# Graph attention layer with per-destination softmax over typed nodes and edges

A Trainium2 kernel in raw Bass, and a series of changes to it. Each change is traced through the code, then its result is given.

The kernel walks 125 chunks of 25 edges per partition, in 25 iterations over 5 buffer sets `u`. For each chunk the Pool gathers rows of `table_dram` into `gath[u]`, while the PE forms the remaining rows by one-hot products (`select`), the destination scores, the message products in `ps_msg` and the sign counts in `ps_signs`. The Vector engine adds messages, runs a running maximum into `mrun` and a weighted scan from `keep` and `terms` into `sums`; the Scalar engine takes the exponentials and signs, and sends `rows[u]` to `rows_dram`. Counting semaphores order the engines, many of them started at one so that `count(n)` is n + 1. After the loop, runs that cross partitions are joined and each node's last row becomes the output.

## The inputs

The reference program's inputs, by name, type and shape:

~~~text
x: float32 [12500, 32]
src: int32 [400000]
dst: int32 [400000]
edge_attr_16: float32 [400000, 16]
edge_type_8: int32 [400000]
node_type_4: int32 [12500]
L0_gnn_hetero_w: float32 [4, 32, 32]
L0_gnn_hetero_b: float32 [4, 32]
L0_gnn_edge_type_emb: float32 [8, 16]
L0_gnn_edge_attr_w: float32 [16, 16]
L0_gnn_att_w: float32 [96, 1]
L0_gnn_lin_w: float32 [48, 32]
~~~

## The kernel

This version passes the check below. Parts that the changes do not touch are left out, as marked.

~~~python
import concourse.bass as bass
from concourse import mybir
from contextlib import ExitStack
N_NODES = 12500
N_EDGES = 400000
F_IN = 32
F_EDGE = 16
N_NODE_TYPES = 4
N_EDGE_TYPES = 8
SLOPE = 0.2
P = 128
EPP = N_EDGES // P
NPP = -(-N_NODES // P)
N_PAD = P * NPP
T = 25
CHUNKS = EPP // T
U = 5
ITERS = CHUNKS // U
BLOCK = 5
BPC = T // BLOCK
N_BLOCKS = N_EDGES // BLOCK
NO_ROWS = 10
DIGITS = (98, 4, 4, 8, 8)
DIGIT_AT = (0, 98, 102, 106, 114)
KD = sum(DIGITS)
LO = 128
PICK_T = 4
PICKS = -(-T // PICK_T)
TS = (4, 3, 4, 3, 4)
TS_BEFORE = (0, 4, 7, 11, 14)
TS_ITER = sum(TS)
TSM = max(TS)
SEL = CHUNKS * TSM
G = 5
TG = T // G
YW = F_IN + 2
NG = 7
GN = NPP // NG
VW = F_IN + 1
RW = F_IN + 3
META = 2 * T + 1
BIG = 3.0e38
OUT_OF = -float(2 ** 126)
ROUND = 12582912.0
N7 = 7
NODE_ITERS = NPP // N7
WARM_UP = 14
MB = N7 * N_NODE_TYPES
def gnn_kernel(nc, x, meta, dst_rows, dst_tmajor, type_tmajor, sel_src, row_edges, row_last, edge_attr_t, node_type,
               hetero_wT, hetero_bT, edge_type_emb, edge_attr_w, att_w, lin_w, out):
    fp32, bf16, i32 = mybir.dt.float32, mybir.dt.bfloat16, mybir.dt.int32
    ALU, ACT, AX = mybir.AluOpType, mybir.ActivationFunctionType, mybir.AxisListType
    ds = bass.ds
    table_dram = nc.dram_tensor("table_dram", (N_PAD, YW), fp32, kind="Internal").ap()
    digit_dram = nc.dram_tensor("digit_dram", (len(DIGITS), CHUNKS, T * P), bf16, kind="Internal").ap()
    score_dram = nc.dram_tensor("score_dram", (N_PAD,), fp32, kind="Internal").ap()
    sel_code_dram = nc.dram_tensor("sel_code_dram", (CHUNKS, TSM * P), mybir.dt.float16, kind="Internal").ap()
    rows_dram = nc.dram_tensor("rows_dram", (N_EDGES + N_PAD * BLOCK, RW), fp32, kind="Internal").ap()
# ... lines 59 to 63 left out
    with ctx:
        def sb(name, shape, dt=fp32):
            return ctx.enter_context(nc.sbuf_tensor(name, shape, dt))
        def sem(name):
            return ctx.enter_context(nc.semaphore(name))
# ... lines 69 to 96 left out
        table = node_buf[:, 0:NPP * YW].rearrange("p (n f) -> p n f", f=YW)
        def in_node_buf(at, shape, parts=P):
            size = shape[0] * shape[1]
            return node_buf[0:parts, at:at + size].rearrange("p (a b) -> p a b", b=shape[1])
# ... lines 101 to 119 left out
        dst_f = sb("dst_f", [P, EPP])
        hi_f = sb("hi_f", [P, EPP])
        dst_i = hi_f[:].bitcast(i32)
        meta_sb = [sb(f"meta{u}", [P, META], i32) for u in range(U)]
        attr_sb = [sb(f"attr{u}", [G * F_EDGE, TG * P]) for u in range(U)]
        hib_sb = [sb(f"hib{u}", [P, T * P], bf16) for u in range(U)]
        gath = [sb(f"gath{u}", [P, T, YW]) for u in range(U)]
        rows = [sb(f"rows{u}", [P, T, RW]) for u in range(U)]
        onehot = sb("onehot", [P, T * P], bf16)
        digit_i = node_buf[:, 0:EPP].bitcast(i32)
        digit_b = [onehot[:, 0:EPP], *(b[:, 0:EPP] for b in hib_sb[1:])]
        type_i = h[:].rearrange("p n f -> p (n f)")[:, 0:EPP].bitcast(i32)
        eae_s = in_node_buf(0, [2, TG * P // 2], G * F_EDGE)
        eae = in_node_buf(TG * P, [2, TG * P // 2], G * F_EDGE)
        dstc = [sb(f"dstc{u}", [P, T + 1]) for u in range(U)]
        hic = [sb(f"hic{u}", [P, BPC]) for u in range(U)]
        loc = [sb(f"loc{u}", [P, BPC]) for u in range(U)]
        sign_hi = hi_f[:, 0:BPC * P // 2].bitcast(bf16).rearrange("p (t m) -> p t m", m=P)
        sign_lo = hi_f[:, BPC * P // 2:BPC * (P + NPP) // 2].bitcast(bf16).rearrange("p (t m) -> p t m", m=NPP)
        pen = sb("pen", [P, T])
        dscore = sb("dscore", [P, T])
        msg = in_node_buf(2 * TG * P, [T, VW])
        alpha = sb("alpha", [P, T])
        mrun = sb("mrun", [P, T + 1])
        args = sb("args", [P, 2, T])
        wts = sb("wts", [P, 2, T])
        terms = in_node_buf(2 * TG * P + T * VW, [VW, T + 1])
        keep = sb("keep", [P, VW, T + 1])
        sums = sb("sums", [P, VW, T + 1])
        sel_code = sb("sel_code", [P, SEL], mybir.dt.float16)
        sel_node = sb("sel_node", [P, SEL])
        code_sb = [dst_f[:, (NG + u) * (TSM * P // 2):(NG + u + 1) * (TSM * P // 2)].bitcast(mybir.dt.float16)
                   for u in range(U)]
        sel_onehot = dst_f[:, 0:NG * TSM * P // 2].bitcast(bf16).rearrange("p (g e) -> p g e", g=NG)
        sel_mask = sb("sel_mask", [P, TSM, GN])
        sel_prod = h[:].rearrange("p n f -> p (n f)")[:, T * NPP:T * NPP + VW * GN].rearrange("p (f n) -> p f n", n=GN)
        table_group = [table[:, g * GN:(g + 1) * GN, 0:VW].rearrange("p n f -> p f n") for g in range(NG)]
        part_rest = [b[:].rearrange("p a b -> p (a b)")[:, 0:VW * GN].rearrange("p (f n) -> p f n", n=GN)
                     for b in (*rows, *hm)]
        def part_of(k, g):
            return parts[:, k, g, :].rearrange("p (f n) -> p f n", n=GN)
        last_in_buf = [(buf.rearrange("p (n j f) -> p n j f", j=BLOCK, f=RW), n) for buf, n in (
            *((b[:].bitcast(fp32)[:, 0:9 * BLOCK * RW], 9) for b in hib_sb),
            (dst_f[:, 0:17 * BLOCK * RW], 17), (hi_f[:, 0:17 * BLOCK * RW], 17),
            (node_buf[:, 0:19 * BLOCK * RW], 19))][::-1]
        last_at = [sum(n for _, n in last_in_buf[0:k]) for k in range(len(last_in_buf) + 1)]
        is_node = hm[0][:].rearrange("p a b -> p (a b)")[:, 0:NPP * (BLOCK + 1)].rearrange("p (n j) -> p n j", j=BLOCK + 1)
        is_last = hm[1][:].rearrange("p a b -> p (a b)")[:, 0:NPP * BLOCK].rearrange("p (n j) -> p n j", j=BLOCK)
        no_rows = gath[0][:].rearrange("p a b -> p (a b)")[:, 0:NO_ROWS * RW].rearrange("p (n f) -> p n f", f=RW)
        sel_tmp = [h[:].rearrange("p n f -> p (n f)")[:, k * 2 * SEL:(k + 1) * 2 * SEL] for k in range(3)]
        differ = sb("differ", [P, P], bf16)
        sign_sums = sb("sign_sums", [P, NPP])
        sign_parts = sb("sign_parts", [P, 3, NPP], bf16)
# ... lines 173 to 178 left out
        head = sb("head", [P, 8])
        head_idx = sb("head_idx", [P, 2], i32)
        own = sb("own", [P, RW])
        tails = sb("tails", [P, RW])
        contrib = sb("contrib", [P, P])
        mtail = sb("mtail", [P, P])
        wtail = sb("wtail", [P, P])
        wtailT = sb("wtailT", [P, P])
        fix = sb("fix", [P, 4])
        joined = sb("joined", [P, RW])
        scale = sb("scale", [P, 2, NPP])
        falls = sb("falls", [P, 2])
        unsorted = sb("unsorted", [P, 1])
        unsorted_i = sb("unsorted_i", [P, 1], i32)
        before_me = sb("before_me", [P, P])
        tile_rows = sb("tile_rows", [P, RW])
        next_row = sb("next_row", [P, 2])
        mg = sb("mg", [P, 8])
        merge_idx = sb("merge_idx", [P, 2], i32)
        def bank(name, n=1):
            return ctx.enter_context(nc.psum_tensor(name, [P, n, 512], fp32))
        ps_attr = bank("ps_attr", 2)
        ps_msg = bank("ps_msg", 2)
        ps_pick = bank("ps_pick", 2)
        ps_misc = bank("ps_misc", 2)
        ps_sel = ps_misc
        ps_signs = ps_msg[:, 1, 2 * G * VW:2 * G * VW + NPP]
        ps_hmT = [ps_attr, ps_pick]
        weights_in = sem("weights_in")
        zeroed = sem("zeroed")
        diag_in = sem("diag_in")
        x_in = sem("x_in")
        dst_in = sem("dst_in")
        consts = sem("consts")
        dve_step = sem("dve_step")
        signs_ready = sem("signs_ready")
        signs_mm = sem("signs_mm")
        signs_summed = sem("signs_summed")
        places_ready = sem("places_ready")
        sign_parts_ready = sem("sign_parts_ready")
        differ_mm = sem("differ_mm")
        node_w_mm = sem("node_w_mm")
        node_w_sb = sem("node_w_sb")
        node_b7_ready = sem("node_b7_ready")
        maskT_sb = sem("maskT_sb")
        head_counted = sem("head_counted")
        var_ready = sem("var_ready")
        dev_ready = sem("dev_ready")
        zeros_ready = sem("zeros_ready")
        hm_ready = sem("hm_ready")
        hmT_mm = sem("hmT_mm")
        hmT_sb = sem("hmT_sb")
        tab_mm = sem("tab_mm")
# ... lines 232 to 250 left out
        sel_read = sem("sel_read")
        gather_turns = sem("gather_turns")
        meta_in = [sem(f"meta_in{u}") for u in range(U)]
        attr_in = [sem(f"attr_in{u}") for u in range(U)]
        hib_in = [sem(f"hib_in{u}") for u in range(U)]
        gathered = [sem(f"gathered{u}") for u in range(U)]
        stored = [sem(f"stored{u}") for u in range(U)]
        attr_mm = sem("attr_mm")
        eae_scaled = sem("eae_scaled")
        eae_ready = sem("eae_ready")
        msg_mm = sem("msg_mm")
        msg_added = sem("msg_added")
        onehot_ready = sem("onehot_ready")
        pick_mm = sem("pick_mm")
# ... lines 265 to 267 left out
        keep_ready = sem("keep_ready")
        sums_ready = sem("sums_ready")
        rows_sums = sem("rows_sums")
        head_idx_ready = sem("head_idx_ready")
# ... lines 272 to 305 left out
        out_done = sem("out_done")
        def count(n):
            return n + 1
        def selected(i, u):
            return i * TS_ITER + TS_BEFORE[u]
        def start_at_one(eng, *sems):
            for s in sems:
                eng.sem_inc(s, 1)
        def is_unsorted(eng):
            eng.wait_ge(unsorted_ready, 1)
            return eng.value_load(unsorted_i[0:1, 0:1], min_val=0, max_val=1)
        block = ctx.enter_context(nc.Block())
        @block.sync
        def _(sp):
            def load_hib(c, u):
                for k, (n, at) in enumerate(zip(DIGITS, DIGIT_AT)):
                    sp.dma_start(hib_sb[u][at:at + n, :], digit_dram[k, ds(c, 1), :].rearrange("a e -> (a e)")
                                 .partition_broadcast(n)).then_inc(hib_in[u], 16)
            def load_code(c, u):
                sp.dma_start(code_sb[u], sel_code_dram[ds(c, 1), :].rearrange("a e -> (a e)")
                             .partition_broadcast(P)).then_inc(code_in[u], 16)
            def load_attr(c, u):
                sp.dma_start(attr_sb[u][:], edge_attr_t[:, ds(c, 1), :].rearrange("k a m -> k (a m)")).then_inc(
                    attr_in[u], 16)
# ... lines 330 to 374 left out
            with sp.Fori(1, ITERS) as i:
                for u in range(U):
                    sp.wait_ge(sums_ready, count(i * U + u + 1 - U))
                    sp.dma_start(meta_sb[u][:], meta[:, ds(i * U + u, 1), :].rearrange("p a m -> p (a m)")).then_inc(
                        meta_in[u], 16)
# ... lines 380 to 384 left out
            flag = is_unsorted(sp)
            sp.wait_ge(sel_mm, count(ITERS * TS_ITER))
            sp.dma_start(x_sb, x).then_inc(x_in, 16)
            with sp.If(flag < 1):
                sp.dma_start(tails[:], rows_pm[:, EPP - 1, :]).then_inc(tails_in, 16)
                sp.wait_ge(tails_in, 16)
            with sp.If(flag >= 1):
                sp.wait_ge(node_rows_out, 16)
                with sp.Fori(0, EPP) as t:
# ... lines 394 to 396 left out
                    sp.wait_ge(merge_row_ready, t + 1)
                    sp.sem_inc(sp_turns, 1)
            for k in range(len(last_in_buf)):
                n = slice(last_at[k], last_at[k + 1])
                sp.wait_ge(out_ready, k + 1)
                sp.dma_start(out[:, n, :], h[:, n, :]).then_inc(out_done, 16)
            sp.wait_ge(out_done, 16 * len(last_in_buf))
            sp.wait_ge(table_out, 16)
        @block.gpsimd
        def _(pool):
            nc.gpsimd.memset(attr_w[:], 0.0).then_inc(zeroed, 1)
            nc.gpsimd.memset(msg_w[:], 0.0).then_inc(zeroed, 1)
            nc.gpsimd.memset(ident[:], 0.0).then_inc(consts, 1)
            pool.wait_ge(consts, 1)
            nc.gpsimd.affine_select(out=ident[:], in_=ident[:], compare_op=ALU.not_equal, fill=1.0, base=0,
                                    pattern=[[-1, P]], channel_multiplier=1).then_inc(consts, 1)
            for tile, base, step, mult in ((part, 0, 0, 1), (free98, 0, 1, 0), (free128, 0, 1, 0),
                                           (node_id, 0, 1, NPP), (types8, 0, 1, 0),
                                           (group_row, 0, -N_NODE_TYPES, 1),
                                           (part_group, 0, P, 1)):
                nc.gpsimd.iota(tile[:], [[step, tile.shape[1]]], base=base, channel_multiplier=mult,
                               allow_small_or_imprecise_dtypes=True).then_inc(consts, 1)
            for k, pattern in enumerate(([[1, 4], [0, 32]], [[0, 4], [1, 4], [0, 8]], [[0, 16], [1, 8]])):
                nc.gpsimd.iota(lo_digit[k][:], pattern, base=0, channel_multiplier=0,
                               allow_small_or_imprecise_dtypes=True).then_inc(consts, 1)
            pool.wait_ge(table_out, 16)
            pool.wait_ge(node_rows_out, 16)
            with pool.Fori(0, ITERS) as i:
                for u in range(U):
                    pool.wait_ge(meta_in[u], (i + 1) * 16)
                    pool.sem_inc(gather_turns, 1)
                    for t in range(T - TS[u]):
                        nc.gpsimd.indirect_dma_start(
                            gath[u][:, t, :], None, table_dram,
                            bass.IndirectOffsetOnAxis(ap=meta_sb[u][:, t:t + 1], axis=0)).then_inc(gathered[u], 16)
            for u in range(U):
                pool.wait_ge(stored[u], 16 * ITERS + 1)
            flag = is_unsorted(pool)
            with pool.If(flag < 1):
                pool.wait_ge(head_idx_ready, 1)
                nc.gpsimd.indirect_dma_start(own[:], None, rows_dram,
                                             bass.IndirectOffsetOnAxis(ap=head_idx[:, 0:1], axis=0)).then_inc(own_in, 16)
                pool.wait_ge(joined_ready, 1)
                nc.gpsimd.indirect_dma_start(rows_dram, bass.IndirectOffsetOnAxis(ap=head_idx[:, 1:2], axis=0),
                                             joined[:], None, bounds_check=N_EDGES - 1, oob_is_err=False).then_inc(
                    joined_out, 16)
                pool.wait_ge(joined_out, 16)
            with pool.If(flag >= 1):
                pool.wait_ge(node_rows_out, 16)
                with pool.Fori(0, EPP) as t:
                    pool.wait_ge(merge_idx_ready, t + 1)
                    pool.sem_inc(gather_turns, 1)
                    nc.gpsimd.indirect_dma_start(
                        own[:], None, rows_dram,
                        bass.IndirectOffsetOnAxis(ap=merge_idx[:, 0:1], axis=0)).then_inc(node_in, 16)
                    pool.wait_ge(merge_row_ready, t + 1)
                    pool.sem_inc(gather_turns, 1)
                    nc.gpsimd.indirect_dma_start(
                        rows_dram, bass.IndirectOffsetOnAxis(ap=merge_idx[:, 1:2], axis=0), joined[:], None,
                        bounds_check=N_EDGES + N_PAD * BLOCK - 1, oob_is_err=False).then_inc(merge_out, 16)
                    pool.wait_ge(merge_out, t * 16 + 16)
                    pool.sem_inc(gather_turns, 1)
            pool.wait_ge(pos_ready, 1)
            for k, (buf, w) in enumerate(last_in_buf):
                for n in range(w):
# ... lines 462 to 466 left out
        def _(act):
# ... lines 468 to 498 left out
            def scale_attr(c):
                act.wait_ge(attr_mm, c + 1)
                act.wait_ge(eae_ready, count(c))
                nc.scalar.mul(eae_s, ps_attr[0:G * F_EDGE, :, 0:TG * P // 2], SLOPE).then_inc(eae_scaled, 1)
            def chunk(i, u, final):
                c = i * U + u
                act.wait_ge(places_ready, c + 1)
                act.wait_ge(signs_mm, count(c))
                for t in range(BPC):
                    nc.scalar.activation(sign_hi[:, t, :], half128[:], ACT.Sign, bias=hic[u][:, t:t + 1],
# ... lines 509 to 517 left out
                act.wait_ge(exp_done, c + 1)
                act.wait_ge(sums_ready, count(c))
                nc.scalar.copy(keep[:, :, 1:T + 1], wts[:, 1:2, :].broadcast_to([P, VW, T])).then_inc(
                    keep_ready, 1)
                if not final:
                    scale_attr(c + 1)
                act.wait_ge(sums_ready, count(c + 1))
                nc.scalar.copy(rows[u][:, :, 0:VW], sums[:, :, 1:T + 1].rearrange("p f t -> p t f")).then_inc(
                    rows_sums, 1)
                act.wait_ge(rows_sums, count(c + 1))
                act.dma_start(rows_pm[:, ds(c * T, T), :], rows[u][:]).then_inc(stored[u], 16)
            scale_attr(0)
# ... lines 530 to 545 left out
        def _(pe):
            pe.sem_inc(tab_mm, 2)
            start_at_one(pe, pick_mm, msg_mm, sel_mm, signs_mm)
            pe.wait_ge(weights_in, 9 * 16)
# ... lines 550 to 556 left out
            def transposes(n, k):
                pe.wait_ge(hm_ready, n + 1)
                if not isinstance(n, int) or n:
                    pe.wait_ge(hmT_sb, n)
                    pe.wait_ge(maskT_sb, n)
                nc.tensor.transpose(ps_msg[0:MB, k, 0:P], hmask[k][:], ident[:])
                for j in range(N7):
                    last = nc.tensor.transpose(ps_hmT[k][:, j // 4, j % 4 * P:(j % 4 + 1) * P], hm[k][:, j, :],
                                               ident[:])
                last.then_inc(hmT_mm, 1)
            def products(n, k):
                pe.wait_ge(hmT_sb, count(n + 1))
                pe.wait_ge(maskT_sb, count(n + 1))
                pe.wait_ge(tab_sb, n + 1)
                nc.tensor.matmul(ps_misc[:, k, 0:N7 * YW], maskT[k][:], node_b7[:].rearrange("p a b -> p (a b)"),
                                 start=True, stop=False)
                for j in range(N7):
                    last = nc.tensor.matmul(ps_misc[:, k, j * YW:(j + 1) * YW], hmT[k][:, j * P:(j + 1) * P],
                                            node_w[:], start=False, stop=(j == N7 - 1))
                last.then_inc(tab_mm, 1)
# ... lines 577 to 594 left out
            pe.wait_ge(diag_in, 3 * G * 16)
            def select(i, u, j):
                pe.wait_ge(sel_onehot_ready if j else sel_first_ready, i * U + u + 1)
                pe.wait_ge(sel_read, count(selected(i, u) + (j - 1 if j > 1 else 0)))
                for g in range(NG):
                    for k in range(3):
                        last = nc.tensor.matmul(ps_sel[:, j % 2, 0:VW * GN], sel_onehot[:, g, j * P:(j + 1) * P],
                                                parts[:, k, g, :], start=(g == 0 and k == 0),
                                                stop=(g == NG - 1 and k == 2))
                last.then_inc(sel_mm, 1)
            def dst_scores(c, g):
                pe.wait_ge(onehot_ready, c + 1)
                pe.wait_ge(picked, count(c * PICKS + (g - 1 if g else 0)))
                for t in range(g * PICK_T, min(T, (g + 1) * PICK_T)):
                    j = t - g * PICK_T
                    for k in range(3):
                        last = nc.tensor.matmul(ps_pick[:, g % 2, j * LO:(j + 1) * LO],
                                                onehot[0:KD, t * P:(t + 1) * P], s_dst[0:KD, k, :],
                                                start=(k == 0), stop=(k == 2))
                last.then_inc(pick_mm, 1)
            def attr_product(i, u):
                pe.wait_ge(attr_in[u], (i + 1) * 16)
                for b in range(2):
                    last = nc.tensor.matmul(ps_attr[0:G * F_EDGE, b, 0:TG * P // 2], attr_w[:],
                                            attr_sb[u][:, b * (TG * P // 2):(b + 1) * (TG * P // 2)],
                                            start=True, stop=True)
                last.then_inc(attr_mm, 1)
            def chunk(i, u, final):
                c = i * U + u
                after = (i if u < U - 1 else i + 1, (u + 1) % U)
                dst_scores(c, 0)
                dst_scores(c, 1)
                if not final:
                    select(*after, 0)
                dst_scores(c, 2)
                dst_scores(c, 3)
                pe.wait_ge(eae_ready, count(c + 1))
                if not final:
                    attr_product(*after)
                pe.wait_ge(msg_added, count(c))
                pe.wait_ge(signs_summed, count(c + 1))
                eae_flat = eae.rearrange("k a b -> k (a b)")
                for g in range(TG):
                    last = nc.tensor.matmul(ps_msg[:, g // 3, g % 3 * G * VW:(g % 3 + 1) * G * VW],
                                            eae_flat[:, g * P:(g + 1) * P], msg_w[:], start=True, stop=True)
                last.then_inc(msg_mm, 1)
                for g in range(4, PICKS):
                    dst_scores(c, g)
                if not final:
                    select(*after, 1)
                    select(*after, 2)
                pe.wait_ge(signs_ready, c + 1)
                pe.wait_ge(msg_added, count(c + 1))
                for t in range(BPC):
                    last = nc.tensor.matmul(ps_signs, sign_hi[:, t, :], sign_lo[:, t, :], start=(t == 0),
                                            stop=(t == BPC - 1))
                last.then_inc(signs_mm, 1)
                if not final:
                    for j in range(3, TS[after[1]]):
                        select(*after, j)
            attr_product(0, 0)
            pe.wait_ge(parts_ready, 1)
            for j in range(TS[0]):
                select(0, 0, j)
            with pe.Fori(0, ITERS - 1) as i:
                for u in range(U):
                    chunk(i, u, False)
            for u in range(U):
                chunk(ITERS - 1, u, u == U - 1)
            pe.wait_ge(sign_parts_ready, 1)
            for k in range(3):
                last = nc.tensor.matmul(ps_misc[:, 1, 0:NPP], differ[:], sign_parts[:, k, :], start=(k == 0),
                                        stop=(k == 2))
            last.then_inc(differ_mm, 1)
            flag = is_unsorted(pe)
            with pe.If(flag < 1):
                pe.wait_ge(tails_in, 16)
                pe.wait_ge(head_idx_ready, 1)
                nc.tensor.transpose(ps_misc[:, 0, 0:P], mtail[:], ident[:]).then_inc(mtail_mm, 1)
                pe.wait_ge(texp_done, 1)
                nc.tensor.transpose(ps_misc[:, 0, P:2 * P], wtail[:], ident[:]).then_inc(wtailT_mm, 1)
                pe.wait_ge(wtailT_sb, 1)
                nc.tensor.matmul(ps_misc[:, 0, 2 * P:2 * P + VW], wtailT[:], tails[:, 0:VW], start=True,
                                 stop=True).then_inc(tsum_mm, 1)
            with pe.If(flag >= 1):
                with pe.Fori(0, EPP) as t:
# ... lines 681 to 689 left out
        def _(dve):
            v = nc.vector
            dve.sem_inc(tab_sb, 2)
            start_at_one(dve, maskT_sb, eae_ready, signs_summed, picked, msg_added, sums_ready, sel_read)
            steps = [0]
            def done(ins, at=0):
                steps[0] += 1
                ins.then_inc(dve_step, 1)
                dve.wait_ge(dve_step, at + steps[0])
            def step(ins):
                steps[0] += 1
                ins.then_inc(dve_step, 1)
                return steps[0]
            def need(k, at):
                dve.wait_ge(dve_step, at + k)
            def stage(own_steps):
                taken = [0]
                def stage_done(ins, at=0):
                    taken[0] += 1
                    ins.then_inc(own_steps, 1)
                    dve.wait_ge(own_steps, at + taken[0])
                return stage_done
            def dst_first(u):
                return dstc[u][:, 1:T + 1].rearrange("p (a b) -> p a b", b=BLOCK)[:, :, 0]
# ... lines 714 to 733 left out
            v.memset(no_rows[:, :, VW + 1:RW], -1.0).then_inc(node_rows_ready, 1)
            v.memset(ps_signs, 0.0)
            done(v.memset(mrun[:], 0.0))
            dve.wait_ge(weights_in, 9 * 16)
# ... lines 738 to 762 left out
            def by_type(n, k):
                v.tensor_tensor(hm[k][:].rearrange("p n (k f) -> p n k f", f=F_IN),
                                h[:, ds(n * N7, N7), :].unsqueeze(2).broadcast_to([P, N7, N_NODE_TYPES, F_IN]),
                                tmask[:, ds(n * N7, N7), :].unsqueeze(3).broadcast_to([P, N7, N_NODE_TYPES, F_IN]),
                                ALU.mult)
                v.tensor_copy(hmask[k][:].rearrange("p (n k) -> p n k", k=N_NODE_TYPES),
                              tmask[:, ds(n * N7, N7), :]).then_inc(hm_ready, 1)
            def from_psum(n, k):
                dve.wait_ge(hmT_mm, n + 1)
                dve.wait_ge(tab_mm, n + 1)
                v.tensor_copy(maskT[k][:], ps_msg[0:MB, k, 0:P]).then_inc(maskT_sb, 1)
            def table_rows(n, k):
                dve.wait_ge(tab_mm, n + 3)
                v.tensor_scalar(table[:, ds(n * N7, N7), :],
                                ps_misc[:, k, 0:N7 * YW].rearrange("p (n f) -> p n f", f=YW), 1.0, None,
                                ALU.mult).then_inc(tab_sb, 1)
# ... lines 779 to 789 left out
            def div98(to, src):
                done(v.tensor_scalar(to, src, 1.0 / NPP, 0.5 / NPP - 0.5, ALU.mult, ALU.add))
                done(v.tensor_scalar(to, to, ROUND, ROUND, ALU.add, ALU.subtract))
# ... lines 793 to 887 left out
            def select_onehots(u, tiles, ready):
                for g in range(NG):
                    last = v.tensor_scalar(sel_onehot[:, g, tiles], code_sb[u][:, tiles], part_group[:, g:g + 1],
                                           None, ALU.is_equal)
                last.then_inc(ready, 1)
            def select_first(i, u):
                c = i * U + u
                dve.wait_ge(code_in[u], (i + 1) * 16)
                if not isinstance(c, int) or c:
                    dve.wait_ge(sel_mm, count(selected(i, u) - TS[u - 1] + 1))
                select_onehots(u, slice(0, P), sel_first_ready)
            def select_others(i, u):
                c = i * U + u
                dve.wait_ge(sel_mm, count(selected(i, u)))
                select_onehots(u, slice(P, TS[u] * P), sel_onehot_ready)
                return step(v.tensor_tensor(sel_mask[:], sel_node[:, ds(c * TSM, TSM)].unsqueeze(2).broadcast_to(
                    [P, TSM, GN]), free98[:, 0:GN].unsqueeze(1).broadcast_to([P, TSM, GN]), ALU.is_equal))
            def take_product(i, u, j):
                dve.wait_ge(sel_mm, count(selected(i, u) + j + 1))
                v.tensor_tensor(sel_prod, ps_sel[:, j % 2, 0:VW * GN].rearrange("p (f n) -> p f n", n=GN),
                                sel_mask[:, j:j + 1, :].broadcast_to([P, VW, GN]), ALU.mult).then_inc(sel_read, 1)
            def take_sum(i, u, j):
                dve.wait_ge(sel_read, count(selected(i, u) + j + 1))
                return step(v.tensor_reduce(gath[u][:, T - 1 - j, 0:VW], sel_prod, AX.X, ALU.add))
            def picks(c, g):
                dve.wait_ge(pick_mm, count(c * PICKS + g + 1))
                tiles = slice(g * PICK_T, min(T, (g + 1) * PICK_T))
                n = tiles.stop - tiles.start
                v.tensor_reduce(dscore[:, tiles], ps_pick[:, g % 2, 0:n * LO].rearrange("p (t m) -> p t m", m=LO),
                                AX.X, ALU.max).then_inc(picked, 1)
            def sum_signs(c):
                dve.wait_ge(signs_mm, count(c))
                dve.wait_ge(signs_summed, count(c))
                v.tensor_tensor(sign_sums[:], sign_sums[:], ps_signs, ALU.add).then_inc(signs_summed, 1)
            def dst_onehot(i, u):
                dve.wait_ge(hib_in[u], (i + 1) * 16 * len(DIGITS))
                v.tensor_scalar(onehot[0:KD, :], hib_sb[u][0:KD, :], row_code[0:KD, :], None, ALU.is_equal).then_inc(
                    onehot_ready, 1)
            def chunk(i, u, at, final):
                c = i * U + u
                after = (i if u < U - 1 else i + 1, (u + 1) % U)
                k_pen = step(v.tensor_tensor(pen[:], dstc[u][:, 1:T + 1], dstc[u][:, 0:T], ALU.is_equal))
                picks(c, 0)
# ... lines 931 to 934 left out
                dve.wait_ge(eae_scaled, c + 1)
                dve.wait_ge(msg_mm, count(c))
                v.tensor_tensor(eae, eae_s, ps_attr[0:G * F_EDGE, :, 0:TG * P // 2], ALU.max).then_inc(
                    eae_ready, 1)
                if not final:
                    k_sel = select_others(*after)
                    need(k_sel, at)
                    take_product(*after, 0)
                picks(c, 2)
                if not final:
                    take_sum(*after, 0)
                    if not isinstance(i, int) or c + 2 < CHUNKS:
                        select_first(i if u < U - 2 else i + 1, (u + 2) % U)
                for g in range(3, PICKS):
                    picks(c, g)
                if not final:
                    dst_onehot(*after)
                dve.wait_ge(gathered[u], (i + 1) * (16 * (T - TS[u])))
                dve.wait_ge(msg_mm, count(c + 1))
                v.tensor_tensor(msg[:, 0:3 * G, :], gath[u][:, 0:3 * G, 0:VW],
                                ps_msg[:, 0, 0:3 * G * VW].rearrange("p (t f) -> p t f", f=VW), ALU.add)
                v.tensor_tensor(msg[:, 3 * G:T, :], gath[u][:, 3 * G:T, 0:VW],
                                ps_msg[:, 1, 0:2 * G * VW].rearrange("p (t f) -> p t f", f=VW),
                                ALU.add).then_inc(msg_added, 1)
                step(v.tensor_copy(mrun[:, 0:1], mrun[:, T:T + 1]))
                dve.wait_ge(msg_added, count(c + 1))
                dve.wait_ge(picked, count((c + 1) * PICKS))
                k = step(v.tensor_tensor(alpha[:], msg[:, :, F_IN], dscore[:], ALU.add))
                if not final:
                    take_product(*after, 1)
                need(k, at)
                k = step(v.scalar_tensor_tensor(alpha[:], alpha[:], SLOPE, alpha[:], ALU.mult, ALU.max))
                if not final:
                    take_sum(*after, 1)
                need(k, at)
                k = step(v.tensor_tensor_scan(mrun[:, 1:T + 1], pen[:], alpha[:], mrun[:, 0:1], ALU.add, ALU.max))
                if not final:
                    place(0, *after, at)
                need(k, at)
                k = step(v.tensor_tensor(args[:, 1, :], mrun[:, 0:T], pen[:], ALU.add))
                v.tensor_tensor(args[:, 0, :], alpha[:], mrun[:, 1:T + 1], ALU.subtract)
                need(k, at)
                v.tensor_tensor(args[:, 1, :], args[:, 1, :], mrun[:, 1:T + 1], ALU.subtract).then_inc(
                    args_ready, 1)
                if not final:
                    place(1, *after, at)
                dve.wait_ge(sums_ready, count(c))
                v.tensor_copy(terms[:, :, 0:1], sums[:, :, T:T + 1])
                if not final:
                    place(2, *after, at)
                if not final:
                    take_product(*after, 2)
                if not final:
                    place(3, *after, at)
                dve.wait_ge(exp_done, c + 1)
                v.tensor_copy(terms[:, F_IN, 1:T + 1], wts[:, 0, :])
                k = step(v.tensor_tensor(terms[:, 0:F_IN, 1:T + 1].rearrange("p f t -> p t f"), msg[:, :, 0:F_IN],
                                         wts[:, 0, :].unsqueeze(2).broadcast_to([P, T, F_IN]), ALU.mult))
                if not final:
                    k_take = take_sum(*after, 2)
                dve.wait_ge(keep_ready, c + 1)
                dve.wait_ge(rows_sums, count(c))
                need(k, at)
                v.tensor_tensor_scan(sums[:].rearrange("p f t -> p (f t)"), keep[:].rearrange("p f t -> p (f t)"),
                                     terms.rearrange("p f t -> p (f t)"), 0.0, ALU.mult,
                                     ALU.add).then_inc(sums_ready, 1)
                if not final:
                    for j in range(3, TS[after[1]]):
                        need(k_take, at)
                        take_product(*after, j)
                        k_take = take_sum(*after, j)
            dve.wait_ge(table_out, 16)
            select_first(0, 0)
            need(select_others(0, 0), 0)
            dst_onehot(0, 0)
            for j in range(TS[0]):
                take_product(0, 0, j)
                need(take_sum(0, 0, j), 0)
            select_first(0, 1)
            before = steps[0]
            STEPS = U * 12 + TS_ITER
            with dve.Fori(0, ITERS - 1) as i:
                for u in range(U):
                    chunk(i, u, i * STEPS, False)
            assert steps[0] == before + STEPS
            steps[0] = before + STEPS * (ITERS - 1)
            for u in range(U):
                chunk(ITERS - 1, u, 0, u == U - 1)
            sum_signs(CHUNKS)
            dve.wait_ge(signs_summed, count(CHUNKS + 1))
            done(v.tensor_copy(sign_parts[:, 0, :], sign_sums[:]))
            done(v.tensor_tensor(cnt[:], sign_sums[:], sign_parts[:, 0, :], ALU.subtract))
# ... lines 1027 to 1060 left out
            with dve.If(flag >= 1):
# ... lines 1062 to 1064 left out
                STEPS = 14
# ... lines 1066 to 1125 left out
def kernel(x, src, dst, edge_attr_16, edge_type_8, node_type_4, L0_gnn_hetero_w, L0_gnn_hetero_b,
# ... lines 1127 to 1139 left out
    row_edges = np.stack([rows[:, 0], rows[:, -1], np.concatenate([none, rows[:-1, -1]]),
                          np.concatenate([rows[1:, 0], none])], axis=1)
    attr = np.asarray(edge_attr_16).reshape(P, CHUNKS, TG, G, F_EDGE).transpose(3, 4, 1, 2, 0)
    sel = src.reshape(P, CHUNKS, T)[:, :, :T - 1 - TSM:-1]
    arrays = {
# ... lines 1145 to 1151 left out
        "row_last_in": rows[:, -1],
        "edge_attr_t_in": attr.reshape(G * F_EDGE, CHUNKS, TG * P),
        "node_type_in": np.concatenate([node_type, np.zeros((pad,), node_type.dtype)]).reshape(P, NPP),
        "hetero_wT_in": np.asarray(L0_gnn_hetero_w).transpose(2, 0, 1).reshape(F_IN, N_NODE_TYPES * F_IN),
# ... lines 1156 to 1163 left out
    for name in list(arrays):
        arrays[name] = np.ascontiguousarray(arrays[name])
        args.append(nc.dram_tensor(name, arrays[name].shape, mybir.dt.from_np(arrays[name].dtype),
                                   kind="ExternalInput").ap())
    out = nc.dram_tensor("out_dram", (P, NPP, F_IN), mybir.dt.float32, kind="ExternalOutput").ap()
# ... lines 1169 to 1172 left out
~~~

## The check

Each version is built for the chip and then run in the instruction-level simulator with its race detector on. The run must end, and the outputs must be finite and agree with the reference within bounds. A version can fail by a data race (a PSUM bank conflict among them), a semaphore race, a deadlock, NaN or inf, wrong values, a read of memory that it has not written, or a refusal by the build. The simulator fills memory that was never written with NaN and refuses most reads of bytes that still belong to an earlier tile.

## Change 1, to the kernel above

~~~diff
--- before.py
+++ after.py
@@ -643,15 +643,15 @@
                 if not final:
                     select(*after, 1)
                     select(*after, 2)
+                if not final:
+                    for j in range(3, TS[after[1]]):
+                        select(*after, j)
                 pe.wait_ge(signs_ready, c + 1)
-                pe.wait_ge(msg_added, count(c + 1))
+                pe.wait_ge(sums_ready, count(c + 1))
                 for t in range(BPC):
                     last = nc.tensor.matmul(ps_signs, sign_hi[:, t, :], sign_lo[:, t, :], start=(t == 0),
                                             stop=(t == BPC - 1))
                 last.then_inc(signs_mm, 1)
-                if not final:
-                    for j in range(3, TS[after[1]]):
-                        select(*after, j)
             attr_product(0, 0)
             pe.wait_ge(parts_ready, 1)
             for j in range(TS[0]):
~~~

The PE's `chunk` now issues the remaining `select` calls before the `ps_signs` products, which wait on `sums_ready` in place of `msg_added`. Two things are to be checked: whether the Vector engine can raise `sums_ready` to `count(c + 1)` without anything that the PE issues after that wait, and whether each moved `select` finds `sel_read` and `sel_onehot_ready` raised without the `ps_signs` products of its chunk.

The DVE's scan of chunk c raises `sums_ready`, which starts at one, to `count(c + 1)`. The printed DVE waits before it that this chunk's PE instructions must meet are `pick_mm`, `msg_mm` at `count(c + 1)`, and `sel_mm` up to the value that `take_product(*after, 2)` asks for. The PE issues `dst_scores`, the message products and `select(*after, 0)` to `select(*after, 2)` ahead of the new wait. The printed `signs_mm` waits, in `sum_signs` and in the ACT's `chunk`, ask for `count(c)`, which the previous chunk's products gave. The scan needs nothing behind the wait. It also follows `dve.wait_ge(msg_added, count(c + 1))`, so `ps_signs` is still written after the additions have read that bank.

`TS` holds 3 and 4, so only j = 3 moves. It needs `sel_read` at `count(selected(i, u) + 2)`, raised by `take_product(*after, 1)` once that has read the same bank of `ps_misc`, before the scan. `sel_onehot_ready` comes from `select_others(*after)`, ahead of `picks(c, 2)`. Neither waits for this chunk's `ps_signs` products, so no circle forms.

Verdict: it passes the check.

Result: the version passed the check.

## Change 2, on top of change 1

~~~diff
--- before.py
+++ after.py
@@ -143,7 +143,6 @@
         mrun = sb("mrun", [P, T + 1])
         args = sb("args", [P, 2, T])
         wts = sb("wts", [P, 2, T])
-        terms = in_node_buf(2 * TG * P + T * VW, [VW, T + 1])
         keep = sb("keep", [P, VW, T + 1])
         sums = sb("sums", [P, VW, T + 1])
         sel_code = sb("sel_code", [P, SEL], mybir.dt.float16)
@@ -202,7 +201,8 @@
         ps_pick = bank("ps_pick", 2)
         ps_misc = bank("ps_misc", 2)
         ps_sel = ps_misc
-        ps_signs = ps_msg[:, 1, 2 * G * VW:2 * G * VW + NPP]
+        terms = ps_msg[:].rearrange("p a b -> p (a b)")[:, 0:VW * (T + 1)].rearrange("p (f t) -> p f t", f=VW)
+        ps_signs = ps_msg[:, 1, VW * (T + 1) - 512:VW * (T + 1) - 512 + NPP]
         ps_hmT = [ps_attr, ps_pick]
         weights_in = sem("weights_in")
         zeroed = sem("zeroed")
@@ -631,7 +631,7 @@
                 pe.wait_ge(eae_ready, count(c + 1))
                 if not final:
                     attr_product(*after)
-                pe.wait_ge(msg_added, count(c))
+                pe.wait_ge(sums_ready, count(c))
                 pe.wait_ge(signs_summed, count(c + 1))
                 eae_flat = eae.rearrange("k a b -> k (a b)")
                 for g in range(TG):
~~~

The change places `terms` over the two banks of `ps_msg`, shifts `ps_signs` behind it, and makes the message products wait on `sums_ready`. Two things are to be checked: whether every PE write into `ps_msg` is ordered against the Vector engine's writes and scan of `terms`, and whether the new `ps_signs` columns stay inside bank 1 and apart from those of `terms` and the message products.

In chunk c the DVE writes `terms` with three instructions, all behind `dve.wait_ge(msg_mm, count(c + 1))` and behind the additions that move the products into `msg`. The scan then reads `terms` and raises `sums_ready` to `count(c + 1)`. The PE writes `ps_msg` twice per chunk: the message products wait for `sums_ready` at `count(c)`, the scan of chunk c - 1, and the `ps_signs` products wait for `count(c + 1)`, the scan of chunk c. The Trainium skill's page "TensorE: Matmul & The Clock Gate" states that matmuls complete in program order, so `msg_mm` covers the earlier `ps_signs` products too. No PE write is open between that wait and the scan.

`terms` has 33 * 26 = 858 columns: all 512 of bank 0 and 0:346 of bank 1. `ps_signs` begins at 858 - 512 = 346 and ends at 444, inside the bank. The message products use 0:495 and 0:330, clear of `ps_signs`. They share columns with `terms`, but are already in `msg` when `terms` is written. `v.memset(ps_signs, 0.0)` follows the name to the new columns.

Verdict: it passes the check.

Result: the version passed the check.

## Change 3, on top of change 2

~~~diff
--- before.py
+++ after.py
@@ -631,7 +631,7 @@
                 pe.wait_ge(eae_ready, count(c + 1))
                 if not final:
                     attr_product(*after)
-                pe.wait_ge(sums_ready, count(c))
+                pe.wait_ge(msg_added, count(c))
                 pe.wait_ge(signs_summed, count(c + 1))
                 eae_flat = eae.rearrange("k a b -> k (a b)")
                 for g in range(TG):
@@ -996,7 +996,7 @@
                 dve.wait_ge(rows_sums, count(c))
                 need(k, at)
                 v.tensor_tensor_scan(sums[:].rearrange("p f t -> p (f t)"), keep[:].rearrange("p f t -> p (f t)"),
-                                     terms.rearrange("p f t -> p (f t)"), 0.0, ALU.mult,
+                                     ps_msg[:].rearrange("p a b -> p (a b)")[:, 0:VW * (T + 1)], 0.0, ALU.mult,
                                      ALU.add).then_inc(sums_ready, 1)
                 if not final:
                     for j in range(3, TS[after[1]]):
~~~

The change makes the message products wait on `msg_added` instead of `sums_ready` and has the scan name its `ps_msg` columns directly. Two things are to be checked: whether the slice of `ps_msg` names the elements of `terms` in the same order, and whether the waits on `msg_added` and `signs_summed` together order the products after the previous chunk's scan has read `ps_msg`.

`terms` is `ps_msg` flattened by `"p a b -> p (a b)"`, cut to `0:VW * (T + 1)`, which is 858 columns, and split into 33 rows of 26. Flattening it again gives column f * 26 + t, the index from which it was made. The slice in the scan therefore names the same 858 elements in the same order, matching `keep` and `sums`.

`msg_added` reaches `count(c)` with the second addition of chunk c - 1, which stands ahead of that chunk's scan, so this wait alone leaves the scan open. `signs_summed` reaches `count(c + 1)` by `sum_signs(c)`, which first waits for `signs_mm` at `count(c)`. That count is given by the `ps_signs` products of chunk c - 1, and those stand behind `pe.wait_ge(sums_ready, count(c + 1))`, which for chunk c - 1 means `count(c)`: its scan. The PE itself passes that wait before it enters chunk c. In chunk 0 there is no earlier scan. The writes of `terms` stay behind `msg_mm` at `count(c + 1)`, so no PE write meets them.

Verdict: it passes the check.

Result: the version passed the check.

## Change 4, to the kernel above

~~~diff
--- before.py
+++ after.py
@@ -16,6 +16,7 @@
 CHUNKS = EPP // T
 U = 5
 ITERS = CHUNKS // U
+TURNS = (5, 10, 15, 20)
 BLOCK = 5
 BPC = T // BLOCK
 N_BLOCKS = N_EDGES // BLOCK
@@ -426,6 +427,9 @@
                     pool.wait_ge(meta_in[u], (i + 1) * 16)
                     pool.sem_inc(gather_turns, 1)
                     for t in range(T - TS[u]):
+                        if t in TURNS:
+                            pool.wait_ge(gathered[u], i * (16 * (T - TS[u])) + 16 * t)
+                            pool.sem_inc(gather_turns, 1)
                         nc.gpsimd.indirect_dma_start(
                             gath[u][:, t, :], None, table_dram,
                             bass.IndirectOffsetOnAxis(ap=meta_sb[u][:, t:t + 1], axis=0)).then_inc(gathered[u], 16)
~~~

The change adds, before gathers 5, 10, 15 and 20 of each chunk, a Pool wait on `gathered[u]` and an increment of `gather_turns`. Two things are to be checked: whether each threshold equals the full count of all gathers issued so far on `gathered[u]`, and whether nothing that uses `gather_turns` depends on the number of its increments per chunk.

Each gather adds 16 to `gathered[u]`, and a chunk issues `T - TS[u]` of them, 21 or 22. When the Pool reaches a wait in iteration `i`, it has issued `i * (T - TS[u]) + t` gathers on that semaphore. The threshold `i * (16 * (T - TS[u])) + 16 * t` is 16 times that number: for `u` = 0, `i` = 1, `t` = 5 it is 336 + 80 = 416, and 26 gathers have been issued. Only all of them together reach it, so the wait has one meaning. Every gather awaited has already been issued and waits for nothing further, so the Pool cannot block itself. The value 20 lies inside `range(21)`, so each of the four waits occurs in every chunk.

`gather_turns` is raised by the Pool once per chunk in the kernel above and five times here. The printed lines only increment it; none waits on it or reads its value. The DVE waits on `gathered[u]` itself, for `(i + 1) * (16 * (T - TS[u]))`, and the number of gathers per chunk is unchanged.

Verdict: it passes the check.

Result: the version passed the check.

## Change 5, to the kernel above

This one passes the check and is taken as given; a later change starts from it.

~~~diff
--- before.py
+++ after.py
@@ -16,6 +16,7 @@
 CHUNKS = EPP // T
 U = 5
 ITERS = CHUNKS // U
+TURNS = (8, 15)
 BLOCK = 5
 BPC = T // BLOCK
 N_BLOCKS = N_EDGES // BLOCK
~~~

## Change 6, to the kernel above

~~~diff
--- before.py
+++ after.py
@@ -996,7 +996,7 @@
                 dve.wait_ge(rows_sums, count(c))
                 need(k, at)
                 v.tensor_tensor_scan(sums[:].rearrange("p f t -> p (f t)"), keep[:].rearrange("p f t -> p (f t)"),
-                                     terms.rearrange("p f t -> p (f t)"), 0.0, ALU.mult,
+                                     ps_msg[:].rearrange("p a b -> p (a b)")[:, 0:VW * (T + 1)], 0.0, ALU.mult,
                                      ALU.add).then_inc(sums_ready, 1)
                 if not final:
                     for j in range(3, TS[after[1]]):
~~~

The change has the scan that forms `sums` take its second input from a flat slice of `ps_msg` instead of from `terms`. Two things are to be checked: whether those `ps_msg` columns hold the values that `chunk` writes into `terms` when the scan runs, and whether no PE write into `ps_msg`, the `ps_signs` products included, can overlap the scan's read.

In the kernel above `terms` is a view of `node_buf`, and the three writes of `chunk` go there. Columns 0 to 857 of `ps_msg` hold other things: message products in 0:495 of the first bank and 0:330 of the second, and then 16 columns of `ps_signs`, which begins at 330. No printed line writes 495:512 of the first bank. The scan would sum wrong values. That is a fault in the values; the next one is a fault in the order of the engines, met at the scan itself.

The PE's `ps_signs` products write the second bank of `ps_msg` behind `signs_ready` and `pe.wait_ge(msg_added, count(c + 1))`. The DVE raises that count with its second addition, well ahead of the scan. The last printed DVE wait on the PE before the scan is in `take_product(*after, 2)`, for `sel_mm` of `select(*after, 2)`, which the PE issues just before those products. So they can run while the scan reads the same bank on the same partitions. The Trainium skill's page "PSUM — Partial Sum Buffer" states that the hardware does not arbitrate there and that colliding reads mostly return wrong data.

Verdict: it fails with a data race.

Result: the version failed with a data race.

~~~text
PsumBankConflict: PSUM bank conflict (core 0): DVE READ(ps_msg) and the earlier PE WRITE(ps_msg) both use PSUM bank 3, partitions 0-31, and nothing orders them: the earlier instruction is PE instruction #477 and engine DVE is only synchronized with PE instructions through #472. Two engines may not access one 2048-byte PSUM bank within the same 32-partition quadrant at the same time, reads included and whether or not their bytes overlap (here partitions 0-127 on PE and 0-127 on DVE): the bank is one single-ported RAM per partition and the hardware does not arbitrate. On trn2 the NEFF runs to completion and NRT reports TRAINIUM_NC_ERROR_TYPE_PSUM_COLLISION (NRT_EXEC_COMPLETED_WITH_ERR, code 1004), a colliding read can return corrupted data and a colliding Activation or DVE write is mostly dropped; measured for every pairing of a PE write, an Activation read or write and a DVE read or write in one block, clean across quadrants and across banks. Order the two with a semaphore wait, or put them on different banks. (neuron-cc's scheduler fences such pairs, in a pass concourse does not run; Tile serializes the accesses to each PSUM bank.)
[cut]
~~~

## Change 7, on top of change 5

~~~diff
--- before.py
+++ after.py
@@ -427,6 +427,9 @@
                     pool.wait_ge(meta_in[u], (i + 1) * 16)
                     pool.sem_inc(gather_turns, 1)
                     for t in range(T - TS[u]):
+                        if t in TURNS:
+                            pool.wait_ge(gathered[u], i * (16 * (T - TS[u])) + 16 * (t - 1))
+                            pool.sem_inc(gather_turns, 1)
                         nc.gpsimd.indirect_dma_start(
                             gath[u][:, t, :], None, table_dram,
                             bass.IndirectOffsetOnAxis(ap=meta_sb[u][:, t:t + 1], axis=0)).then_inc(gathered[u], 16)
~~~

The change adds, before gathers 8 and 15 of each chunk, a Pool wait on `gathered[u]` for `16 * (t - 1)` past the chunk's base and an increment of `gather_turns`. Two things are to be checked: whether the base `i * (16 * (T - TS[u]))` matches the count left by earlier iterations, and whether the awaited value is well defined with all gathers then in flight on `gathered[u]`.

Every gather adds 16 to `gathered[u]`, and each iteration issues `T - TS[u]` gathers on it, 21 or 22. After `i` iterations the full count is `i * (16 * (T - TS[u]))`, 336 or 352 per iteration, which is exactly the base of the new threshold. The base holds.

Before the wait at `t` = 8 in the first chunk, gathers 0 to 7 are issued with no wait among them: eight DMAs, 128 in all, on `gathered[0]`. The threshold is 16 * 7 = 112. Gathers 0 to 6 give 112, and gathers 1 to 7 give it too, with gather 0 still open. The DMAs run on engines that finish independently, so their order of issue does not fix which seven arrive first. One value has two meanings, and the wait is a semaphore race at its first occurrence. On a chip no data would suffer: gather 8 writes its own slice, and the DVE reads `gath[u]` only after the full `(i + 1) * (16 * (T - TS[u]))`. The rule broken is the check's, that a wait must be met in one way.

Verdict: it fails with a semaphore race.

Result: the version failed with a semaphore race.

~~~text
SemaphoreRace: Pool (I-500) waits for semaphore $165 gathered0 >= 112, which can be met by Pool (I-473) (incremented it to 16), Pool (I-476) (incremented it to 32), Pool (I-479) (incremented it to 48), Pool (I-482) (incremented it to 64), Pool (I-485) (incremented it to 80), Pool (I-488) (incremented it to 96), Pool (I-491) (incremented it to 112) and also by Pool (I-476) (incremented it to 32), Pool (I-479) (incremented it to 48), Pool (I-482) (incremented it to 64), Pool (I-485) (incremented it to 80), Pool (I-488) (incremented it to 96), Pool (I-491) (incremented it to 112), Pool (I-494) (incremented it to 128): on hardware the wait may pass after either.
~~~
